# A change to a kernel

A Trainium2 kernel in Tile for eight cores. Each change is traced through the code before it is run; then its result is given, and at the end why.

## The inputs

From the reference program:

~~~python
kernel_name = 'mk_xattn_seq_d2_seqx_r4_04096b'
~~~

The reference program's inputs, by name, type and shape, before any split over the cores:

~~~text
x: bfloat16 [32, 112, 320]
ctx_2048: bfloat16 [32, 375, 512]
fside_S_0: bfloat16 [112]
L0_xattn_Wq: bfloat16 [320, 320]
L0_xattn_Wk: bfloat16 [320, 512]
L0_xattn_Wv: bfloat16 [320, 512]
L0_xattn_Wk_ip: bfloat16 [320, 512]
L0_xattn_Wv_ip: bfloat16 [320, 512]
L0_xattn_Wo: bfloat16 [320, 320]
L0_xattn_bo: bfloat16 [320]
L1_xattn_W_q: bfloat16 [320, 320]
L1_xattn_W_k: bfloat16 [512, 320]
L1_xattn_W_v: bfloat16 [512, 320]
L1_xattn_W_k_ip: bfloat16 [512, 320]
L1_xattn_W_v_ip: bfloat16 [512, 320]
L1_xattn_W_out: bfloat16 [320, 320]
L1_xattn_b_out: bfloat16 [320]
~~~

## The kernel

This version passes the check below.

~~~python
import ml_dtypes
import numpy as np
from concourse import mybir
import concourse.bass as bass
F32 = mybir.dt.float32
BF = mybir.dt.bfloat16
AF = mybir.ActivationFunctionType
ALU = mybir.AluOpType
AX = mybir.AxisListType
I32 = mybir.dt.int32
SH = ("core_a", "core_b", "hbm")
NB, S, C, T, E, H = 4, 112, 320, 375, 512, 20
TXT0, TXT1 = 77, 371
KP = 400
OFF = (0, 128, 192)
OFFQ = (OFF, (0, 128, 256))
ROWS0 = (128, 128, 119)
ROWS1 = (128, 128, 115)
ROWSU = (128, 128, 116)
LIM0 = (4.0 * 60.0) ** 2
LIM1 = (4.0 * 37.0) ** 2
RK0, RX, RV0, RWO, RL1 = 7500.0, 5400.0, 9500.0, 21000.0, 22500.0
RC = (5800.0, 12800.0, 14300.0, 16500.0)
DUE0 = (38400.0, 20500.0, 69000.0, 101300.0)
DUE1 = (53500.0, 74900.0, 111000.0, 125600.0)
EOFF = (20000.0, 16500.0, 24100.0, 2800.0)
SLACK = 130.0
STICK = 1340.0
LEAVE = 860.0
C1 = 8.0 * float(np.log(2.0))
Z1 = 256.0
def input_shard_spec():
    return {"x": (SH, None, None), "ctx_2048": (SH, None, None)}
def _tables():
    p = np.arange(128)
    k = p % 32
    ident = np.eye(128)
    bones = (p[:, None] // 16 == p[None, :] // 16)
    ipm = [((k >= 16 + 4 * b) & (k < 20 + 4 * b)) * 1.0 for b in range(NB)]
    def strip(cols):
        t = np.zeros((128, 72))
        for c, v in cols.items():
            t[:, c] = v
        return t
    mt = (p < 77) * 1.0
    ss = [strip({31: mt, 32: 1 - mt}), strip({32: 1.0}), strip({31: (p == 115), 39: (p == 115)}), strip({31: 1.0})] + [strip({31: m}) for m in ipm] + \
        [strip({31: p < 115})]
    c = np.arange(32)
    def sel(f):
        return np.concatenate([f(k[:, None], c[None, :], g) for g in range(5)], 1) * 1.0
    s0 = sel(lambda r, c, g: r == 2 * g + c // 16)
    s1 = sel(lambda r, c, g: ((r == g) & (c < 16)) | ((r == 8 + g) & (c >= 16)))
    s4 = sel(lambda r, c, g: (r == g) & (c < 16))
    fx = np.zeros((2 + NB, 128, 32))
    fx[0, :, 8], fx[0, :, 9:] = mt, (1 - mt)[:, None]
    fx[1, :, 9:] = 1.0
    for b in range(NB):
        fx[2 + b, :, 4:] = ipm[b][:, None]
    tb = np.concatenate([ident, bones] + ss + [s0, s1, s4] + list(fx), 1).astype(np.float32).astype(ml_dtypes.bfloat16)
    mA = (p // 16 % 2 == 0) * 1.0
    fl = np.where((k >= 8) & (k < 13), 1e-12, 1.0)
    tf = np.stack([mA, 1 - mA, mt, 1 - mt, fl] + [0.25 * m for m in ipm] + ipm, 1)
    return np.ascontiguousarray(tb), np.ascontiguousarray(tf.astype(np.float32))
def kernel(tc, ins, outs):
    nc = tc.nc
    out = outs[0]
    tb_np, tf_np = _tables()
    tb_d = nc.inline_tensor(tb_np)
    tf_d = nc.inline_tensor(tf_np)
    cx = ins["ctx_2048"][:, :, :].rearrange("b t c -> (b t) c")
    xf = ins["x"][:, :, :].rearrange("b t c -> (b t) c")
    pools = []
    def pool(name, bufs=1, psum=False):
        cm = tc.psum_pool(name=name, bufs=bufs) if psum else tc.sbuf_pool(name=name, bufs=bufs)
        pools.append(cm)
        return cm.__enter__()
    shr = pool("shr", 1)
    fix = pool("fix", 1)
    cst = pool("cst")
    wk = pool("wk", 2)
    vp = pool("vp", 2)
    pp = pool("pp", 16)
    kp0 = pool("kp0", 2)
    prp = pool("prp", 6)
    psc = pool("psc", 1, True)
    pacc = pool("pacc", 1, True)
    pgen = pool("pgen", 4, True)
    def ct(shape, dt, name):
        return cst.tile(shape, dt, name=name)
    tb = ct([128, tb_np.shape[1]], BF, "tb")
    tf = ct([128, tf_np.shape[1]], F32, "tf")
    ident, bones = tb[:, 0:128], tb[:, 128:256]
    def strip(i, first):
        o = 256 + 72 * i + 31 - first
        return tb[:, o:o + 32]
    def fixed(i):
        o = 256 + 72 * 9 + 480 + 32 * i
        return tb[:, o:o + 32]
    def selm(i, g):
        o = 256 + 72 * 9 + 160 * i + 32 * g
        return tb[:, o:o + 32]
    def pair_tile(name):
        return shr.tile([128, 2, 4, C], BF, name=name, tag=name)
    ctxT = ct([128, 4, 1536], BF, "ctxT")
    ctxE = ct([128, 4, 16], BF, "ctxE")
    nc.gpsimd.memset(ctxT[:, :, 1500:1536], 0.0)
    def wload(t, src):
        nc.sync.dma_start(out=t, in_=src[:, :].rearrange("(k p) c -> p k c", p=128))
        return t
    e0, e1, e2, e3 = [pair_tile(f"e{i}") for i in range(4)]
    WkT, WkiT, WvT, WviT = e0[:, 0], e0[:, 1], e1[:, 1], e1[:, 0]
    sp, ac = nc.sync, nc.scalar
    xT = ct([128, 3, 448], BF, "xT")
    WqT = ct([128, 3, C], BF, "WqT")
    x_n = ct([S, NB, C], BF, "x_n")
    wq_n = ct([128, 3, C], BF, "wq_n")
    wo_n = ct([128, 3, C], BF, "wo_n")
    bo = ct([128, 3], BF, "bo")
    def wT(t, src):
        sp.dma_start_transpose(t, src[:, :])
    def ctx_piece(a, b):
        sp.dma_start_transpose(ctxT[:, :, a:b], cx[a:b, :])
    def rows320(q, t, src):
        q.dma_start(out=t[:, 0:2, :], in_=src[0:256, :].rearrange("(k p) c -> p k c", p=128))
        q.dma_start(out=t[0:64, 2, :], in_=src[256:320, :])
    ac.dma_start(out=tb[:, 0:128], in_=tb_d[:, 0:128])
    nc.gpsimd.memset(wq_n[64:128, 2, :], 0.0)
    wT(WkT, ins["L0_xattn_Wk"])
    ctx_piece(0, 384)
    ac.dma_start(out=x_n[:], in_=ins["x"][:, :, :].rearrange("b s c -> s b c"))
    rows320(ac, wq_n, ins["L0_xattn_Wq"])
    ac.dma_start(out=tf[:], in_=tf_d[:, :])
    wT(WkiT, ins["L0_xattn_Wk_ip"])
    sp.dma_start(out=tb[:, 128:], in_=tb_d[:, 128:])
    wT(WvT, ins["L0_xattn_Wv"])
    wT(WviT, ins["L0_xattn_Wv_ip"])
    ctx_piece(384, 768)
    ctx_piece(768, 1136)
    ctx_piece(1136, 1488)
    sp.dma_start_transpose(ctxE[:], cx[1484:1500, :])
    nc.vector.tensor_copy(ctxT[:, :, 1488:1500], ctxE[:, :, 4:16])
    rows320(sp, wo_n, ins["L0_xattn_Wo"])
    for i in range(3):
        sp.dma_start(out=bo[:, i:i + 1], in_=ins["L0_xattn_bo"][OFF[i]:OFF[i] + 128].unsqueeze(1))
    Wki1 = wload(e2[:, 0], ins["L1_xattn_W_k_ip"])
    Wk1 = wload(e2[:, 1], ins["L1_xattn_W_k"])
    Wv1 = wload(e3[:, 0], ins["L1_xattn_W_v"])
    Wvi1 = wload(e3[:, 1], ins["L1_xattn_W_v_ip"])
    Wq1 = ct([128, 3, C + 64], BF, "Wq1")
    nc.gpsimd.memset(Wq1[:, :, C:C + 64], 0.0)
    sp.dma_start(out=Wq1[:, 0:2, 0:C], in_=ins["L1_xattn_W_q"][0:256, :].rearrange("(k p) c -> p k c", p=128))
    sp.dma_start(out=Wq1[:, 2, 0:C], in_=ins["L1_xattn_W_q"][192:320, :])
    Wout = ct([128, 5, C], BF, "Wout")
    nc.vector.memset(Wout[:], 0.0)
    for j in range(4):
        sp.dma_start(
            out=Wout[32 * j:32 * j + 16, :, :],
            in_=ins["L1_xattn_W_out"][:, :].rearrange("(g j d) c -> j d g c", j=4, d=16)[j])
    bout = ct([128, C], BF, "bout")
    nc.gpsimd.memset(bout[:], 0.0)
    sp.dma_start(out=bout[0:1, :], in_=ins["L1_xattn_b_out"][:].unsqueeze(0))
    mbc = ct([128, S], BF, "mbc")
    sp.dma_start(out=mbc[:], in_=ins["fside_S_0"][:].unsqueeze(0).broadcast_to([128, S]))
    zeros = ct([128, 512], BF, "zeros")
    nc.vector.memset(zeros[:], 0.0)
    KT1 = ct([128, 3, NB, KP], BF, "KT1")
    nc.gpsimd.memset(KT1[:, :, :, TXT1:KP], 0.0)
    nc.gpsimd.memset(KT1[64:128, 2], 0.0)
    Wk01 = ct([128, 2, 4, 128], BF, "Wk01")
    V1 = ct([128, NB, 3, H, 32], BF, "V1")
    nc.vector.memset(V1[:, :, :, :, 16:32], 0.0)
    U = ct([128, NB, 3, TXT1 + 1], BF, "U")
    nc.gpsimd.memset(U[:, :, :, TXT1:TXT1 + 1], Z1)
    Gip = ct([128, NB, 3, 4], BF, "Gip")
    xTb = ct([128, 3, 448], BF, "xTb")
    x1T = ct([128, 3, 448], BF, "x1T")
    WoT = ct([128, 5, C], BF, "WoT")
    q2 = [ct([128, 3, NB, 2, S], BF, f"q2_{l}") for l in range(2)]
    thr = [ct([128, NB, 3], F32, f"thr{l}") for l in range(2)]
    qmx = [ct([128, NB, 3], F32, f"qmx{l}") for l in range(2)]
    res = ct([S, NB, C], BF, "res")
    def gen():
        return pgen.tile([128, 512], F32, name="gen")
    cnt = [0]
    def evac(o, i, eng=None):
        if eng is None:
            cnt[0] += 1
            eng = "a" if cnt[0] % 2 else "v"
        if eng == "a":
            nc.scalar.activation(o, i, AF.Copy)
        else:
            nc.vector.tensor_copy(o, i)
    def kproj1(b, mc):
        g = gen()
        m = 64 if mc == 2 else 128
        for kc in range(4):
            nc.tensor.matmul(g[0:m, 0:TXT1], Wk1[:, kc, 128 * mc:128 * mc + m], ctxT[:, kc, b * T:b * T + TXT1],
                             start=kc == 0, stop=kc == 3)
        nc.vector.tensor_copy(KT1[0:m, mc, b, 0:TXT1], g[0:m, 0:TXT1])
    def kproj01(dst, b):
        g = gen()
        for t0, t1, i in ((0, TXT0, 0), (TXT0, T, 1)):
            for kc in range(4):
                nc.tensor.matmul(g[:, t0:t1], Wk01[:, i, kc, :], ctxT[:, kc, b * T + t0:b * T + t1], start=kc == 0, stop=kc == 3)
        nc.vector.tensor_copy(dst[64:128, 2, 0:T], g[64:128, 0:T])
        nc.vector.tensor_copy(KT1[0:64, 2, b, 0:TXT1], g[0:64, 0:TXT1])
    def kproj0(dst, b, mc):
        g = gen()
        for t0, t1, W in ((0, TXT0, WkT), (TXT0, T, WkiT)):
            for kc in range(4):
                nc.tensor.matmul(g[:, t0:t1], W[:, kc, OFF[mc]:OFF[mc] + 128], ctxT[:, kc, b * T + t0:b * T + t1],
                                 start=kc == 0, stop=kc == 3)
        nc.vector.tensor_copy(dst[:, mc, 0:T], g[:, 0:T])
    def vproj(W, b, tk):
        g = gen()
        for kc in range(4):
            a = b * T + tk * 128
            nc.tensor.matmul(g[:, 0:C], ctxT[:, kc, a:a + 128], W[:, kc, :], start=kc == 0, stop=kc == 3)
        return g[:, 0:C].rearrange("p (h d) -> p h d", h=H)
    def lim_a(l, b, K):
        m = wk.tile([128, 3], F32, name="mabs")
        nc.vector.tensor_reduce(m[:], K[:, :, 0:T + l], AX.X, ALU.max, apply_absolute_value=True)
        m2 = wk.tile([128, 4], BF, name="m2")
        nc.vector.tensor_tensor(m2[:, 0:3], m[:], m[:], ALU.mult)
        return m2
    def lim_b(l, b, m2):
        g = gen()
        nc.tensor.matmul(g[:, 0:3], bones, m2[:, 0:3], start=True, stop=True)
        r = thr[l][:, b, :]
        nc.vector.tensor_scalar(r, g[:, 0:3], (1.0 / LIM0, 1.0 / LIM1)[l], 1e-20, ALU.mult, ALU.add)
        nc.vector.reciprocal(r, r)
    def q_a(l, b, W, src):
        g = gen()
        for kcs in ((0, 1), (2,)):
            for mc in range(3):
                for kc in kcs:
                    lo = 64 if kc == 2 else 0
                    nc.tensor.matmul(g[:, mc * S:(mc + 1) * S], W[lo:128, kc, OFFQ[l][mc]:OFFQ[l][mc] + 128],
                                     src[lo:128, kc, b * S:(b + 1) * S], start=mc == 0 and kc == 0, stop=kc == 2, skip_group_check=True)
        gq = g[:, 0:3 * S]
        sq = wk.tile([128, 3 * S], BF, name="sq")
        nc.scalar.activation(sq[:], gq, AF.Square)
        qs = wk.tile([128, 3, 2, S], BF, name="qs")
        for e in range(2):
            nc.scalar.activation(qs[:, :, e, :], gq.rearrange("p (m s) -> p m s", m=3), AF.Copy, scale=tf[:, e:e + 1])
        return sq, qs
    def q_b(l, b, sq, qs):
        qn = gen()
        nc.tensor.matmul(qn[:, 0:3 * S], bones, sq[:], start=True, stop=True)
        qv = qn[:, 0:3 * S].rearrange("p (m s) -> p m s", m=3)
        gt = wk.tile([128, 3, S], BF, name="gt")
        nc.vector.tensor_tensor(gt[:], qv, thr[l][:, b, :].unsqueeze(2).broadcast_to([128, 3, S]), ALU.is_le)
        nc.vector.tensor_tensor(q2[l][:, :, b], qs[:], gt[:].unsqueeze(2).broadcast_to([128, 3, 2, S]), ALU.mult)
        nc.vector.tensor_reduce(qmx[l][:, b, :], qv, AX.X, ALU.max)
    G_MC = (0, 0, 1, 1, 2)
    G_R = ((0, 2, 0, 2, 2), (0, 2, 0, 2, 0))
    GO = ((0, 2, 1, 3, 4), (1, 3, 0, 2, 4))
    class Scores:
        def __init__(self, l):
            self.l = l
        def pair(self, b, blks, K):
            ps = psc.tile([128, 2, 512], F32, name="ps")
            p = pp.tile([128, 2, 2, 224], BF, name="p")
            n = len(blks)
            for s, (g, tk) in enumerate(blks):
                mc, r0 = G_MC[g], G_R[self.l][g]
                for r in range(2):
                    lo = 32 * (r0 + r)
                    nc.tensor.matmul(ps[:, r, s * 224:(s + 1) * 224],
                                     K[lo:lo + 32, mc, tk * 128:(tk + 1) * 128],
                                     q2[self.l][lo:lo + 32, mc, b, :, :], start=True, stop=True)
            src = ps[:, :, 0:224 * n].rearrange("p r (s q) -> p s r q", s=n)
            if self.l:
                nc.scalar.activation(p[:, 0:n], src, AF.Exp, scale=0.25, bias=mC1[:])
            else:
                nc.scalar.activation(p[:, 0:n], src, AF.Exp, scale=0.25)
            return [(k, (p, s)) for s, k in enumerate(blks)]
    mC1 = ct([128, 1], F32, "mC1")
    nc.gpsimd.memset(mC1[:], -C1)
    def pv(acc, c0, blocks, rows, stat, first=None, **kw):
        for tk in range(3):
            p, s = blocks[tk]
            n = rows[tk]
            for j in range(4):
                st = tk == 0 if first is None else (first and tk == 0)
                nc.tensor.matmul(acc[32 * j:32 * j + 32, c0:c0 + S], stat(tk, j)[0:n],
                                 p[0:n, s, j // 2, (j % 2) * S:(j % 2 + 1) * S], start=st, stop=tk == 2,
                                 tile_position=(0, 32 * j), skip_group_check=first is not None)
    def spread(i, F, g, o):
        for j in range(4):
            nc.tensor.matmul(o[32 * j:32 * j + 32], selm(i, g)[32 * j:32 * j + 32], F[32 * j:32 * j + 32, :],
                             start=True, stop=True, tile_position=(32 * j, 32 * j))
    def spread_mul(i, F, dst, other, g0, g1):
        n = (g1 - g0) * S
        gx = gen()
        for g in range(g0, g1):
            spread(i, F, g, gx[:, (g - g0) * S:(g - g0 + 1) * S])
        nc.vector.tensor_tensor(dst[:, g0:g1, :], gx[:, 0:n].rearrange("p (g s) -> p g s", s=S), other[:, g0:g1, :], ALU.mult)
    def rsqrt(x, out, name):
        shp = list(x.shape)
        y = wk.tile(shp, F32, name=name + "y")
        t = wk.tile(shp, F32, name=name + "t")
        nc.vector.tensor_scalar(y[:].bitcast(I32), x.bitcast(I32), -0.5, float(0x5F3759DF), ALU.mult, ALU.add)
        for o in (y[:], out):
            nc.vector.scalar_tensor_tensor(t[:], x, -0.5, y[:], ALU.mult, ALU.mult)
            nc.vector.tensor_tensor(t[:], t[:], y[:], ALU.mult)
            nc.vector.scalar_tensor_tensor(o, t[:], 1.5, y[:], ALU.add, ALU.mult)
    wo_e = shr.tile([128, 3, H, 2, 16], BF, name="wo_e", tag="big")
    nc.gpsimd.memset(wo_n[64:128, 2, :], 0.0)
    for cc in range(3):
        nc.gpsimd.tensor_copy(wo_e[:, cc], wo_n[:, cc].rearrange("p (h d) -> p h d", h=H).unsqueeze(2).broadcast_to([128, H, 2, 16]))
    A_, D_, P_ = "act", "dve", "pool"
    class Step:
        def __init__(self, f, pe, posts, deps, due, gen=0, ps=0, take=(), give=(), mode="m"):
            self.mode = mode
            self.f, self.pe, self.posts, self.deps, self.due = f, pe, posts, list(deps), due
            self.use = [("gen", gen), ("ps", ps)]
            self.take, self.give = take, give
            self.done = None
    steps = []
    def add(f, pe, posts=(), deps=(), due=0.0, **kw):
        st = Step(f, pe, list(posts), deps, due, **kw)
        steps.append(st)
        return st
    def at(t):
        st = Step(None, 0, [], [], 0)
        st.done = t
        return st
    SEQ = [[(g, tk) for g in GO[l] for tk in range(3)] for l in range(2)]
    def score_of(i):
        return sorted({k // 2 for k in range(3 * i, 3 * i + 3)})
    RDY = {"k0": at(RK0), "x": at(RX), "v0": at(RV0), "wo": at(RWO), "l1": at(RL1), "ctx": [at(t) for t in RC]}
    def proj0(b, due, st):
        c = [RDY["ctx"][b]]
        def k(mc):
            if mc == 0:
                st["K"] = kp0.tile([128, 3, KP], BF, name="KT0")
                nc.gpsimd.memset(st["K"][:, :, T:KP], 0.0)
                if b:
                    nc.gpsimd.memset(st["K"][0:64, 2, 0:T], 0.0)
            if b and mc == 2:
                kproj01(st["K"], b)
            else:
                kproj0(st["K"], b, mc)
        def v(i):
            if i == 0:
                st["V"] = vp.tile([128, 3, H, 32], BF, name="V0")
                nc.gpsimd.memset(st["V"][:], 0.0)
                nc.scalar.activation(st["V"][:, 0, :, 0:16], vproj(WvT, b, 0), AF.Copy, scale=tf[:, 2:3])
            elif i == 1:
                nc.scalar.activation(st["V"][:, 0, :, 16:32], vproj(WviT, b, 0), AF.Copy, scale=tf[:, 3:4])
            else:
                nc.scalar.activation(st["V"][:, i - 1, :, 16:32], vproj(WviT, b, i - 1), AF.Copy)
        prev = []
        ks = []
        for mc in range(3):
            both = b > 0 and mc == 2
            ks.append(add(lambda mc=mc: k(mc), 780, [(D_, 480)] * (1 + both), c + [RDY["k0"]] + ks[:1] + [k01_step] * both, due - 6000 + 100 * mc, gen=1, take=("kp0",) if mc == 0 else ()))
        la = add(lambda: st.update(m2=lim_a(0, b, st["K"])), 0, [(D_, 1300), (D_, 150)], ks, due - 4500, take=("m2",))
        lb = add(lambda: lim_b(0, b, st["m2"]), 60, [(D_, 130), (D_, 150)], [la], due - 2500, gen=1, give=("m2",))
        qa = add(lambda: st.update(zip(("sq", "qs"), q_a(0, b, WqT, xT))), 550, [(A_, 340), (A_, 430), (A_, 430)], x_steps[b // 2] + wq_steps, due - 4600, gen=1, take=("sq",))
        st["q"] = add(lambda: q_b(0, b, st["sq"], st["qs"]), 180, [(D_, 440), (D_, 440), (D_, 420)], [lb, qa], due - 2000, gen=1, give=("sq",))
        st["k"] = ks
        st["v"] = []
        for i in range(4):
            st["v"].append(add(lambda i=i: v(i), 660, [(A_, 420)], c + [RDY["v0"]] + st["v"][:1], due - 1500 + 1000 * i, gen=1, take=("vp",) if i == 0 else ()))
    def att0(b, due, st, prev):
        d = {}
        q, V = st["q"], st["v"]
        def s(i):
            d.update(sc0.pair(b, SEQ[0][2 * i:2 * i + 2], st["K"]))
        def v(i):
            if i == 0:
                st["A"] = pacc.tile([128, 512], F32, name="accA")
                st["B"] = pacc.tile([128, 512], F32, name="accB")
                st["pvs"] = wk.tile([128, 5, S], BF, name="pvs")
            g = GO[0][i]
            blk = [d[g, tk] for tk in range(3)]
            pv(st["B"], S, blk, ROWS0, lambda tk, j: fixed(min(tk, 1)) if i == 4 else strip(min(tk, 1), 2 * i), first=i == 0)
            if i == 4:
                pv(st["B"], 0, blk, ROWS0, lambda tk, j: st["V"][:, tk, 4 * g + j, :], first=False)
            else:
                pv(st["A"], i * S, blk, ROWS0, lambda tk, j: st["V"][:, tk, 4 * g + j, :])
        def e1():
            st["F"] = wk.tile([128, S], BF, name="F")
            with nc.allow_low_precision(reason="matmul operand"):
                nc.vector.reciprocal(st["F"][:], st["B"][:, S:2 * S])
            st["o0"] = wk.tile([128, 5, S], BF, name="o0")
        def e1b():
            nc.scalar.activation(st["pvs"][:, 0:4, :], st["A"][:, 0:4 * S].rearrange("p (g s) -> p g s", s=S), AF.Copy)
            nc.scalar.activation(st["pvs"][:, 4, :], st["B"][:, 0:S], AF.Copy)
        def e3():
            gx = gen()
            for cc in range(3):
                for i in range(5):
                    nc.tensor.matmul(gx[:, cc * S:(cc + 1) * S], WoT[:, GO[0][i], OFF[cc]:OFF[cc] + 128], st["o0"][:, i, :],
                                     start=i == 0, stop=i == 4)
            nc.vector.tensor_tensor(x1T[:, :, b * S:(b + 1) * S], gx[:, 0:3 * S].rearrange("p (c s) -> p c s", c=3),
                                    xTb[:, :, b * S:(b + 1) * S], ALU.add)
        S_, V_ = [], []
        for i in range(8):
            S_.append(add(lambda i=i: s(i), 230, [(A_, 830 if i < 7 else 480)], [q], due + 1200 * i, ps=1, take=("pp",), mode="s",
                          give=("kp0",) if i == 7 else ()))
        for i in range(5):
            V_.append(add(lambda i=i: v(i), 350, [], [S_[k] for k in score_of(i)] + V + V_[-1:], due + 3600 * i * 0.667 + 3000,
                          mode="v", take=("acc",) if i == 0 else (), give=("vp",) + ("pp",) * 8 if i == 4 else ()))
        e = due + 14000
        f0 = add(e1, 0, [(D_, 850)], [V_[4]], e, take=("ep0",))
        f1 = add(e1b, 0, [(A_, 430), (A_, 170)], [V_[4]], e, give=("acc",))
        f2 = [add(lambda g0=g0, g1=g1: spread_mul(0, st["F"], st["o0"], st["pvs"], g0, g1), 58 * (g1 - g0), [(D_, 130 * (g1 - g0))], [f0, f1], e + 1500, gen=1, mode="t")
              for g0, g1 in ((0, 4), (4, 5))]
        st["x1"] = add(e3, 950, [(D_, 450)], f2 + wo_steps + [xb_step], e + 2000, gen=1, give=("ep0",))
    def x_prep(h, c):
        t = pgen.tile([128, 1024], BF, name="gen")
        for b in range(2):
            nc.tensor.transpose(t[:, b * S:(b + 1) * S], x_n[:, 2 * h + b, OFF[c]:OFF[c] + 128], ident[0:S, 0:S])
        evac(xT[:, c, 2 * h * S:2 * (h + 1) * S], t[:, 0:2 * S])
    def wq_prep(c):
        t = pgen.tile([128, 1024], BF, name="gen")
        for r in range(3):
            nc.tensor.transpose(t[:, 128 * r:128 * r + 128], wq_n[:, r, OFF[c]:OFF[c] + 128], ident)
        evac(WqT[:, c, :], t[:, 0:C])
    def xb_prep():
        for i in range(3):
            nc.gpsimd.tensor_scalar(xTb[:, i, :], xT[:, i, :], bo[:, i:i + 1], None, ALU.add)
    def wo_prep(g):
        t = pgen.tile([128, 1024], BF, name="gen")
        for cc in range(3):
            nc.tensor.transpose(t[:, cc * 128:cc * 128 + 128], wo_e[:, cc, 4 * g:4 * g + 4].rearrange("p h u d -> p (h u d)"), ident)
        evac(WoT[:, g, :], t[:, 0:C])
    ctxS = ct([128, 4, 4, 32], BF, "ctxS")
    Vip = ct([128, C + 16], BF, "Vip")
    rn = ct([128, NB * 4], F32, "rn")
    ones128 = ct([128, 128], BF, "ones128")
    nc.gpsimd.memset(ones128[:], 1.0)
    one_row = ct([128, S], BF, "one_row")
    nc.gpsimd.memset(one_row[:], 0.0)
    nc.gpsimd.memset(one_row[0:1, :], 1.0)
    sc0, sc1 = Scores(0), Scores(1)
    def warm(n):
        g = gen()
        for i in range(n):
            nc.tensor.matmul(g[:, 0:512], zeros[:, 0:128], zeros[:], start=i == 0, stop=i == n - 1)
    def rn_prep():
        sqS = wk.tile([128, 4, NB, 4], BF, name="sqS")
        ipc = ctxT[:, :, 0:1500].rearrange("p k (b t) -> p k b t", b=NB)[:, :, :, TXT1:T]
        nc.vector.tensor_tensor(sqS[:], ipc, ipc, ALU.mult)
        gn = gen()
        for kc in range(4):
            nc.tensor.matmul(gn[:, 0:16], ones128[:], sqS[:, kc].rearrange("p b t -> p (b t)"), start=kc == 0, stop=kc == 3)
        nm = wk.tile([128, 16], F32, name="nm")
        nc.vector.tensor_scalar(nm[:], gn[:, 0:16], 1e-24, None, ALU.max)
        nr = wk.tile([128, 16], F32, name="nr")
        rsqrt(nm[:], nr[:], "nm")
        nc.vector.tensor_scalar(rn[:], nr[:], 0.5, None, ALU.mult)
    def ctxS_prep():
        nc.gpsimd.memset(ctxS[:], 0.0)
        nc.gpsimd.memset(Vip[:, C:C + 16], 0.0)
        for kc in range(4):
            src = ctxT[:, kc, 0:1500].rearrange("p (b t) -> p b t", b=NB)[:, :, TXT1:T].unsqueeze(1).broadcast_to([128, 4, NB, 4])
            nc.gpsimd.tensor_copy(ctxS[:, kc, :, 16:32].rearrange("p j (b t) -> p j b t", b=NB), src)
    def vip_prep():
        g = gen()
        for kc in range(4):
            nc.tensor.matmul(g[:, 0:C], ctxS[:, kc].rearrange("p j c -> p (j c)"), Wvi1[:, kc, :], start=kc == 0, stop=kc == 3)
        nc.scalar.activation(Vip[:, 0:C], g[:, 0:C], AF.Copy)
    def kip_proj():
        g = gen()
        for mc in range(3):
            m = 64 if mc == 2 else 128
            for kc in range(4):
                nc.tensor.matmul(g[0:m, 16 * mc:16 * mc + 16], Wki1[:, kc, 128 * mc:128 * mc + m],
                                 ctxT[:, kc, 0:1500].rearrange("p (b t) -> p b t", b=NB)[:, :, TXT1:T], start=kc == 0, stop=kc == 3)
            nc.vector.tensor_copy(KT1[0:m, mc, :, TXT1 + 1:T + 1], g[0:m, 16 * mc:16 * mc + 16].rearrange("p (b t) -> p b t", b=NB))
    def k01_prep():
        for i, W in enumerate((WkT, WkiT)):
            nc.gpsimd.tensor_copy(Wk01[:, i, :, 0:64], Wk1[:, :, 256:320])
            nc.gpsimd.tensor_copy(Wk01[:, i, :, 64:128], W[:, :, 256:320])
    def proj1(b, due, st, st0):
        c = [RDY["ctx"][b], RDY["l1"]]
        def gram(k):
            g = gen()
            a = b * T + k * 128
            n = T - k * 128
            for kc in range(4):
                nc.tensor.matmul(g[:, 0:n], ctxT[:, kc, a:a + 128], ctxT[:, kc, a:a + n], start=kc == 0, stop=kc == 3)
            m = ROWS1[k]
            nc.vector.tensor_copy(U[:, b, k, k * 128:k * 128 + m], g[:, 0:m])
            nc.vector.tensor_copy(Gip[:, b, k, :], g[:, n - 4:n])
            if k < 2:
                nc.vector.tensor_scalar(U[:, b, k, (k + 1) * 128:TXT1], g[:, 128:n - 4], 2.0, None, ALU.mult)
            nc.gpsimd.tensor_tensor(V1[:, b, k, :, 16 + 4 * b:20 + 4 * b], Gip[:, b, k, :].unsqueeze(1).broadcast_to([128, H, 4]),
                                    rn[:, 4 * b:4 * b + 4].unsqueeze(1).broadcast_to([128, H, 4]), ALU.mult)
        ks = [add(lambda mc=mc: kproj1(b, mc), 770, [(D_, 480)], c, due - 9000 + 100 * mc, gen=1) for mc in range(2 if b else 3)]
        ks += [st0["k"][2]] if b else []
        la = add(lambda: st.update(m2=lim_a(1, b, KT1[:, :, b])), 0, [(D_, 1300), (D_, 150)], ks + [kip_step], due - 5500, take=("m2",))
        lb = add(lambda: lim_b(1, b, st["m2"]), 60, [(D_, 130), (D_, 150)], [la], due - 4000, gen=1, give=("m2",))
        qa = add(lambda: st.update(zip(("sq", "qs"), q_a(1, b, Wq1, x1T))), 550, [(A_, 340), (A_, 430), (A_, 430)], [st0["x1"], RDY["l1"]], due - 4600, gen=1, take=("sq",))
        st["q"] = add(lambda: q_b(1, b, st["sq"], st["qs"]), 180, [(D_, 440), (D_, 440), (D_, 420)], [lb, qa], due - 2500, gen=1, give=("sq",))
        st["v"] = [add(lambda i=i: nc.scalar.activation(V1[:, b, i, :, 0:16], vproj(Wv1, b, i), AF.Copy), 660, [(A_, 420)], c, due - 4000 + 300 * i, gen=1)
                   for i in range(3)]
        st["u"] = [add(lambda k=k: gram(k), 2.05 * (T - 128 * k), [(D_, 200), (D_, 330 - 130 * k), (P_, 400)], c + [rn_step], due - 3500 + 300 * k, gen=1)
                   for k in range(3)]
    def att1(b, due, st, last):
        d = {}
        pr = {}
        def s(i):
            d.update(sc1.pair(b, SEQ[1][2 * i:2 * i + 2], KT1[:, :, b]))
        def v(i):
            if i == 0:
                st["A"] = pacc.tile([128, 512], F32, name="accA")
                st["B"] = pacc.tile([128, 512], F32, name="accB")
                st["pvs"] = wk.tile([128, 5, S], BF, name="pvs")
            g = GO[1][i]
            blk = [d[g, tk] for tk in range(3)]
            if i == 4:
                pv(st["B"], 0, blk, ROWS1, lambda tk, j: V1[:, b, tk, 4 * g + j, :], first=False)
            else:
                pv(st["A"], i * S, blk, ROWS1, lambda tk, j: V1[:, b, tk, 4 * g + j, :])
        def u(i, m):
            g = GO[1][i]
            n = ROWSU[m]
            up = gen()
            for k in range(m + 1):
                p, sl = d[g, k]
                kn = ROWS1[k]
                nc.tensor.matmul(up[0:n, 0:448], U[0:kn, b, k, m * 128:m * 128 + n],
                                 p[0:kn, sl].rearrange("p r q -> p (r q)"), start=k == 0, stop=k == m)
            p, sl = d[g, m]
            t = prp.tile([128, 1, 2, 224], BF, name="pr")
            nc.vector.tensor_tensor(t[0:n, 0], up[0:n, 0:448].rearrange("p (r q) -> p r q", r=2), p[0:n, sl], ALU.mult)
            pr[i, m] = (t, 0)
        def n(i):
            pv(st["B"], 2 * S, [pr[i, m] for m in range(3)], ROWSU, lambda tk, j: strip(8 if tk == 2 else 3, 8 + i), first=i == 0)
            t = pr[i, 2][0]
            for j in range(4):
                nc.tensor.matmul(st["B"][32 * j:32 * j + 32, S:2 * S], strip(2, i)[0:ROWSU[2]], t[0:ROWSU[2], 0, j // 2, (j % 2) * S:(j % 2 + 1) * S],
                                 start=False, stop=True, tile_position=(0, 32 * j), skip_group_check=True)
        def e1():
            zz = wk.tile([128, S], F32, name="zz")
            nc.scalar.activation(zz[:], st["B"][:, S:2 * S], AF.Square, scale=tf[:, 4:5])
            nc.vector.tensor_tensor(zz[:], st["B"][:, 2 * S:3 * S], zz[:], ALU.max)
            st["F"] = wk.tile([128, S], BF, name="F")
            rsqrt(zz[:], st["F"][:], "zr")
            for nm in ("ob", "fu", "pe", "pm", "nu", "o1"):
                st[nm] = wk.tile([128, 5, S], BF, name=nm)
        def e1b():
            nc.scalar.activation(st["pvs"][:, 0:4, :], st["A"][:, 0:4 * S].rearrange("p (g s) -> p g s", s=S), AF.Copy)
            nc.scalar.activation(st["pvs"][:, 4, :], st["B"][:, 0:S], AF.Copy)
        def e3(i0, i1):
            gx = gen()
            for i in range(i0, i1):
                mc, r0 = G_MC[GO[1][i]], G_R[1][GO[1][i]]
                for j in range(4):
                    lo = 32 * (r0 + j // 2)
                    nc.tensor.matmul(gx[32 * j:32 * j + 32, (i - i0) * S:(i - i0 + 1) * S], KT1[lo:lo + 32, mc, b, TXT1 - 15 - 4 * b:TXT1 + 17 - 4 * b],
                                     q2[1][lo:lo + 32, mc, b, j % 2, :], start=True, stop=True, tile_position=(lo, 32 * j))
            w = (i1 - i0) * S
            nc.vector.scalar_tensor_tensor(st["fu"][:, i0:i1, :].rearrange("p g s -> p (g s)"), gx[:, 0:w], tf[:, 5 + b:6 + b],
                                           st["ob"][:, i0:i1, :].rearrange("p g s -> p (g s)"), ALU.mult, ALU.add)
            nc.scalar.activation(st["pe"][:, i0:i1, :], st["fu"][:, i0:i1, :], AF.Exp, scale=tf[:, 9 + b:10 + b])
            nc.vector.scalar_tensor_tensor(st["pm"][:, i0:i1, :], st["pe"][:, i0:i1, :], tf[:, 9 + b:10 + b],
                                           mbc[:].unsqueeze(1).broadcast_to([128, i1 - i0, S]), ALU.mult, ALU.mult)
        def e4():
            z4 = gen()
            for g in range(5):
                for j in range(4):
                    w = fixed(2 + b) if g == 4 else strip(4 + b, g)
                    nc.tensor.matmul(z4[32 * j:32 * j + 32, 0:S], w[32 * j:32 * j + 32], st["pe"][32 * j:32 * j + 32, g, :],
                                     start=g == 0, stop=g == 4, tile_position=(32 * j, 32 * j))
            st["F4"] = wk.tile([128, S], BF, name="F4")
            with nc.allow_low_precision(reason="matmul operand"):
                nc.vector.reciprocal(st["F4"][:], z4[:, 0:S])
        def e5(g0, g1):
            gi = gen()
            for g in range(g0, g1):
                for j in range(4):
                    h = 4 * GO[1][g] + j
                    nc.tensor.matmul(gi[32 * j:32 * j + 32, (g - g0) * S:(g - g0 + 1) * S], Vip[32 * j:32 * j + 32, 16 * h:16 * h + 32],
                                     st["pm"][32 * j:32 * j + 32, g, :], start=True, stop=True, tile_position=(32 * j, 32 * j))
            w = (g1 - g0) * S
            nc.scalar.activation(st["nu"][:, g0:g1, :], gi[:, 0:w].rearrange("p (g s) -> p g s", s=S), AF.Copy)
        def e5b(g0, g1):
            spread_mul(2, st["F4"], st["o1"], st["nu"], g0, g1)
            if not last:
                nc.vector.tensor_tensor(st["o1"][:, g0:g1, :], st["o1"][:, g0:g1, :], st["ob"][:, g0:g1, :], ALU.add)
        def e6a():
            st["go"] = gen()
            for kc in range(3):
                w = 64 if kc == 2 else 128
                nc.tensor.matmul(st["go"][0:S, kc * 128:kc * 128 + w], x1T[:, kc, b * S:(b + 1) * S], ident[:, 128 - w:128],
                                 start=kc == 0, stop=False, skip_group_check=True)
            nc.tensor.matmul(st["go"][0:S, 0:C], one_row[:], bout[:], start=False, stop=False, skip_group_check=True)
            for g in range(5 if last else 0):
                nc.tensor.matmul(st["go"][0:S, 0:C], st["ob"][:, g, :], Wout[:, GO[1][g], :], start=False, stop=False, skip_group_check=True)
        def e6b():
            ov = st["go"][0:S, 0:C]
            for g in range(5):
                nc.tensor.matmul(ov, st["o1"][:, g, :], Wout[:, GO[1][g], :], start=False, stop=g == 4, skip_group_check=True)
            nc.scalar.activation(res[:, b, :], ov, AF.Copy)
        S_, V_, N_ = [], [], []
        for i in range(8):
            S_.append(add(lambda i=i: s(i), 230, [(A_, 830 if i < 7 else 480)], [st["q"]], due + 1900 * i, ps=1, take=("pp",), mode="s"))
        for i in range(5):
            sc = [S_[k] for k in score_of(i)]
            V_.append(add(lambda i=i: v(i), 175, [], sc + st["v"] + st["u"] + V_[-1:] + (N_[:1] if i == 4 else []), due + 3000 + 3200 * i, mode="v", take=("acc",) if i == 0 else ()))
            U_ = [add(lambda i=i, m=m: u(i, m), 235 * (m + 1), [(D_, 560)], sc + st["u"], due + 3300 + 3200 * i + 500 * m, gen=1, take=("prp",)) for m in range(3)]
            N_.append(add(lambda i=i: n(i), 230, [], U_ + N_[-1:] + V_[:1], due + 6500 + 3200 * i, mode="v", give=("prp",) * 3 + (("pp",) * 8 if i == 4 else ())))
        e = due + EOFF[b]
        f0 = add(e1, 0, [(A_, 200), (D_, 300), (D_, 250)] + [(D_, 300)] * 6, [N_[4], V_[4]], e, take=("ep1",))
        f1 = add(e1b, 0, [(A_, 430), (A_, 170)], [N_[4], V_[4]], e, give=("acc",))
        G2 = ((0, 4), (4, 5))
        f2 = [add(lambda g0=g0, g1=g1: spread_mul(1, st["F"], st["ob"], st["pvs"], g0, g1), 58 * (g1 - g0), [(D_, 130 * (g1 - g0))], [f0, f1], e + 1000, gen=1, mode="t")
              for g0, g1 in G2]
        f3 = [add(lambda i0=i0, i1=i1: e3(i0, i1), 60 * (i1 - i0), [(D_, 70 + 117 * (i1 - i0)), (A_, 190 + 95 * (i1 - i0)), (D_, 70 + 117 * (i1 - i0))], f2, e + 2000, gen=1, mode="t")
              for i0, i1 in ((0, 2), (2, 5))]
        f4 = add(e4, 290, [(D_, 850)], f3, e + 3000, gen=1, mode="t")
        f5 = [add(lambda g0=g0, g1=g1: e5(g0, g1), 58 * (g1 - g0), [(A_, 100 + 95 * (g1 - g0))], f3 + [vip_step], e + 3100, gen=1, mode="t") for g0, g1 in G2]
        f6 = [add(lambda g0=g0, g1=g1: e5b(g0, g1), 58 * (g1 - g0), [(D_, (130 if last else 200) * (g1 - g0) + (0 if last else 60))], f5 + [f4], e + 4000, gen=1, mode="t")
              for g0, g1 in G2]
        f7 = add(e6a, 1350 if last else 520, [], f2, e + 3200 if last else e + 5500, take=("go",))
        st["out"] = add(e6b, 830, [(A_, 330)], f6 + [f7], e + 6000, give=("ep1", "go"))
    flag_i = fix.tile([1, 1], mybir.dt.int32, name="flag_i")
    allf = fix.tile([1, 8, 16], BF, name="allf")
    myf = fix.tile([1, 16], BF, name="myf")
    def flags():
        fl = wk.tile([128, 2, NB, 3], F32, name="fl")
        for l in range(2):
            nc.vector.tensor_tensor(fl[:, l], qmx[l][:], thr[l][:], ALU.is_gt)
        fr = wk.tile([128, 1], F32, name="fr")
        nc.vector.tensor_reduce(fr[:], fl[:].rearrange("p l b m -> p (l b m)"), AX.X, ALU.max)
        fb = wk.tile([128, 1], BF, name="fb")
        nc.vector.tensor_copy(fb[:], fr[:])
        g = gen()
        nc.tensor.matmul(g[0:1, 0:128], fb[:], ident, start=True, stop=True)
        nc.vector.tensor_reduce(fr[0:1], g[0:1, 0:128], AX.X, ALU.max)
        nc.vector.tensor_copy(myf[:], fr[0:1].broadcast_to([1, 16]))
    def flags_send():
        with tc.collective(replica_groups=[list(range(8))], shared_outs=[allf[:]], sems=1) as cc:
            (recv,) = cc.sems
            cc.remote_dma_broadcast_einops(allf[:], myf[:], remote_sem=recv, repeat="R p f -> S p R f")
            cc.wait_inc(recv, 16, acquire=[allf[:]])
        fr = wk.tile([1, 1], F32, name="fs")
        nc.vector.tensor_reduce(fr[:], allf[:].rearrange("p r f -> p (r f)"), AX.X, ALU.max)
        nc.vector.tensor_copy(flag_i[:], fr[:])
    wo_steps = [add(lambda g=g: wo_prep(g), 220, [((A_, 400), (D_, 380))[g % 2]], [RDY["wo"]], DUE0[0] + 11000, gen=1) for g in range(5)]
    rn_step = add(rn_prep, 60, [(D_, 2500)], [RDY["ctx"][3]], DUE1[0] - 9000, gen=1)
    kip_step = add(kip_proj, 400, [(D_, 300)], [RDY["ctx"][3], RDY["l1"]], DUE1[0] - 9000, gen=1)
    cs_step = add(ctxS_prep, 0, [(P_, 3000)], [RDY["ctx"][3]], DUE1[0] - 5000)
    k01_step = add(k01_prep, 0, [(P_, 1500)], [RDY["l1"]], DUE0[1] - 9000)
    x_steps = [[add(lambda h=h, c=c: x_prep(h, c), 150, [((A_, 350), (D_, 300))[c % 2]], [RDY["x"]], (-6000.0, 6000.0)[h] + DUE0[0], gen=1) for c in range(3)]
               for h in range(2)]
    wq_steps = [add(lambda c=c: wq_prep(c), 270, [((D_, 400), (A_, 450))[c % 2]], [RDY["x"]], DUE0[0] - 5500, gen=1) for c in range(3)]
    xb_step = add(xb_prep, 0, [(P_, 4200)], x_steps[0] + x_steps[1] + [RDY["wo"]], DUE0[0] + 6500)
    vip_step = add(vip_prep, 660, [(A_, 420)], [cs_step, RDY["l1"]], DUE1[0] + 8000, gen=1)
    s0 = [{} for _ in range(NB)]
    s1 = [{} for _ in range(NB)]
    for b in range(NB):
        proj0(b, DUE0[b], s0[b])
        att0(b, DUE0[b], s0[b], None)
    for b in range(NB):
        proj1(b, DUE1[b], s1[b], s0[b])
        att1(b, DUE1[b], s1[b], b == NB - 1)
    add(flags, 60, [(D_, 700)], [s0[b]["q"] for b in range(NB)] + [s1[b]["q"] for b in range(NB)], DUE1[3] + 9000, gen=1)
    def plan(steps):
        clk = {"pe": 0.0, A_: 0.0, D_: 0.0, P_: 0.0}
        bank = {"gen": [0.0] * 4, "ps": [0.0]}
        tok = {"acc": [0.0], "kp0": [0.0] * 2, "vp": [0.0] * 2, "prp": [0.0] * 6, "pp": [0.0] * 16, "sq": [0.0] * 2, "m2": [0.0] * 2, "ep0": [0.0], "ep1": [0.0] * 2, "go": [0.0]}
        order, mode = [], ""
        users = {}
        left = {}
        ready = []
        for st in steps:
            open_ = {id(x): x for x in st.deps if x.done is None}
            left[id(st)] = len(open_)
            for x in open_:
                users.setdefault(x, []).append(st)
            if not open_:
                ready.append(st)
        while ready:
            best = None
            for st in ready:
                r = max([clk["pe"] if st.pe else 0.0] + [x.done + 110 for x in st.deps])
                ok = True
                for t in set(st.take):
                    k = st.take.count(t)
                    ok = ok and len(tok[t]) >= k
                    if ok:
                        r = max(r, sorted(tok[t])[k - 1])
                if not ok:
                    continue
                for k, n in st.use:
                    if n:
                        r = max(r, sorted(bank[k])[n - 1])
                key = (max(r, clk["pe"] + SLACK), st.due - (STICK if st.mode == mode else LEAVE if mode != "m" and st.mode != "m" else 0) * (st.pe > 0))
                if best is None or key < best[0]:
                    best = (key, r, st)
            assert best, "no step can run"
            _, r, st = best
            ready.remove(st)
            order.append(st)
            t = r + st.pe
            if st.pe:
                t += 109 if st.mode != mode else 0
                mode = st.mode
            if st.pe:
                clk["pe"] = t
            for t_ in st.take:
                tok[t_].remove(min(tok[t_]))
            for e, c in st.posts:
                t = max(t + 110, clk[e]) + c
                clk[e] = t
            st.done = t
            for k, n in st.use:
                for _ in range(n):
                    bank[k].remove(min(bank[k]))
                    bank[k].append(t + 110)
            for t_ in st.give:
                tok[t_].append(t)
            for u in users.get(id(st), []):
                left[id(u)] -= 1
                if not left[id(u)]:
                    ready.append(u)
        assert len(order) == len(steps)
        return order
    with tc.manual_schedule(engines={mybir.EngineType.PE}):
        warm(11)
        for st in plan(steps):
            st.f()
    every = [shr.tile([S, 8, C], BF, name=f"every{b}", tag=f"e{b}") for b in range(NB)]
    def send(src, b):
        with tc.collective(replica_groups=[list(range(8))], shared_outs=[every[b][:]], sems=1) as cc:
            (recv,) = cc.sems
            cc.remote_dma_broadcast_einops(every[b][:], src[:, b, :], remote_sem=recv, repeat="R p f -> S p R f")
            cc.wait_inc(recv, 16, acquire=[every[b][:]])
        nc.sync.dma_start(out=out[:, :, :].rearrange("(r b) s c -> b s r c", b=NB)[b], in_=every[b][:])
    flags_send()
    for b in range(NB):
        send(res, b)
    for cm in reversed(pools[2:]):
        cm.__exit__(None, None, None)
    flag = nc.values_load(flag_i[0:1, 0:1], min_val=0, max_val=1)
    with tc.If(flag > 0):
        exact_path(tc, ins, send, tb_d, tf_d)
    for cm in reversed(pools[:2]):
        cm.__exit__(None, None, None)
def exact_path(tc, ins, send, tb_d, tf_d):
    nc = tc.nc
    pools = []
    def pool(name, bufs=1, psum=False):
        cm = tc.psum_pool(name=name, bufs=bufs) if psum else tc.sbuf_pool(name=name, bufs=bufs)
        pools.append(cm)
        return cm.__enter__()
    cst = pool("x_cst")
    wk = pool("x_wk", 2)
    ps = pool("x_ps", 2, True)
    def ct(shape, name, dt=BF):
        return cst.tile(shape, dt, name="x_" + name)
    def wt(shape, name, dt=BF):
        return wk.tile(shape, dt, name="x_" + name)
    def bank(name="x_g", dt=F32):
        return ps.tile([128, 512], F32, name=name) if dt == F32 else ps.tile([128, 1024], BF, name=name)
    ident = ct([128, 128], "ident")
    nc.sync.dma_start(out=ident[:], in_=tb_d[:, 0:128])
    ones = ct([1, S], "ones")
    nc.gpsimd.memset(ones[:], 1.0)
    mask = ct([S, 1], "mask")
    nc.sync.dma_start(out=mask[:], in_=ins["fside_S_0"][:].unsqueeze(1))
    mask32 = ct([S, 1], "mask32", F32)
    nc.vector.tensor_copy(mask32[:], mask[:])
    def chunks(n):
        return [(k, min(128, n - 128 * k)) for k in range((n + 127) // 128)]
    def load(t, src, n):
        for k, m in chunks(n):
            nc.sync.dma_start(out=t[0:m, k, :], in_=src[128 * k:128 * k + m, :])
        return t
    def transposed(dst, src, r, c):
        for kr, m in chunks(r):
            for kc, n in chunks(c):
                t = bank("x_t", BF)
                nc.tensor.transpose(t[0:n, 0:m], src[0:m, kr, kc * 128:kc * 128 + n], ident[0:m, 0:m])
                nc.vector.tensor_copy(dst[0:n, kc, kr * 128:kr * 128 + m], t[0:n, 0:m])
        return dst
    def w_t(name):
        r, c = ins[name].shape
        nat = wk.tile([128, 3, E], BF, name="x_nat")
        load(nat[:, :, 0:c], ins[name], r)
        return transposed(ct([128, (c + 127) // 128, r], name), nat, r, c)
    def w_n(name):
        r, c = ins[name].shape
        return load(ct([128, (r + 127) // 128, c], name), ins[name], r)
    def row(name):
        t = ct([1, C], name)
        nc.sync.dma_start(out=t[:], in_=ins[name][:].unsqueeze(0))
        return t
    P0, P1 = "L0_xattn_W", "L1_xattn_W_"
    W0 = {n: w_t(P0 + n) for n in ("q", "k", "v", "k_ip", "v_ip", "o")}
    W1 = {n: w_n(P1 + n) for n in ("q", "k", "v", "k_ip", "v_ip", "out")}
    bias = (row("L0_xattn_bo"), row("L1_xattn_b_out"))
    res = ct([S, NB, C], "res")
    def mm(o, lhs, rhs, n):
        cs = chunks(n)
        for k, m in cs:
            nc.tensor.matmul(o, lhs(k, m), rhs(k, m), start=k == 0, stop=k == cs[-1][0])
    def head(W, act, h, n, t0, t1, name):
        g = bank()
        mm(g[0:16, 0:t1 - t0], lambda k, m: W[0:m, k, 16 * h:16 * h + 16], lambda k, m: act[0:m, k, t0:t1], n)
        o = wt([16, T], name)
        nc.vector.tensor_copy(o[:, 0:t1 - t0], g[0:16, 0:t1 - t0])
        return o[:, 0:t1 - t0]
    def natural(W, actT, t0, t1, name):
        o = wt([128, 3, C], name)
        for k, m in chunks(t1 - t0):
            g = bank()
            mm(g[0:m, 0:C], lambda kc, mc: actT[0:mc, kc, t0 + 128 * k:t0 + 128 * k + m], lambda kc, mc: W[0:mc, kc, :], E)
            nc.vector.tensor_copy(o[0:m, k, :], g[0:m, 0:C])
        return o
    def softmax(s, n, scale):
        mx = wt([S, 1], "mx", F32)
        nc.vector.tensor_reduce(mx[:], s, AX.X, ALU.max)
        nc.vector.tensor_scalar(mx[:], mx[:], -scale, None, ALU.mult)
        e = wt([S, T], "e", F32)
        z = wt([S, 1], "z", F32)
        nc.scalar.activation(e[:, 0:n], s, AF.Exp, scale=scale, bias=mx[:], accum_out=z[:])
        nc.vector.reciprocal(z[:], z[:])
        p = wt([S, 1, 384], "p")
        nc.vector.tensor_scalar(p[:, 0, 0:n], e[:, 0:n], z[:], None, ALU.mult)
        return p, transposed(wt([128, 3, S], "pT"), p, S, n)
    def finish_layer(o, W, bias, resid, dst):
        ob = wt([128, 1, C], "ob")
        nc.vector.tensor_copy(ob[0:S, 0], o)
        oT = transposed(wt([128, 3, S], "oT"), ob, S, C)
        g = bank()
        for k, m in chunks(C):
            nc.tensor.matmul(g[0:S, 0:C], oT[0:m, k, :], W[0:m, k, :], start=k == 0, stop=False)
        nc.tensor.matmul(g[0:S, 0:C], ones[:], bias[:], start=False, stop=True)
        nc.vector.tensor_tensor(dst, g[0:S, 0:C], resid, ALU.add)
    for b in range(NB):
        xn = wt([128, 1, C], "xn")
        nc.sync.dma_start(out=xn[0:S, 0, :], in_=ins["x"][b, :, :])
        cn = wt([128, 3, E], "cn")
        load(cn, ins["ctx_2048"][b, :, :], T)
        cT = transposed(wt([128, 4, T], "cT"), cn, T, E)
        xT = transposed(wt([128, 3, S], "xT"), xn, S, C)
        sets = ((0, TXT0, "k", natural(W0["v"], cT, 0, TXT0, "va")), (TXT0, T, "k_ip", natural(W0["v_ip"], cT, TXT0, T, "vb")))
        o = bank("x_o")
        for h in range(H):
            q = head(W0["q"], xT, h, C, 0, S, "q")
            pts = []
            for t0, t1, kn, V in sets:
                k = head(W0[kn], cT, h, E, t0, t1, "k")
                g = bank()
                nc.tensor.matmul(g[0:S, 0:t1 - t0], q, k, start=True, stop=True)
                _, pT = softmax(g[0:S, 0:t1 - t0], t1 - t0, 0.25)
                pts += [(pT[0:m, c, :], V[0:m, c, 16 * h:16 * h + 16]) for c, m in chunks(t1 - t0)]
            for i, (p, V) in enumerate(pts):
                nc.tensor.matmul(o[0:S, 16 * h:16 * h + 16], p, V, start=i == 0, stop=i == len(pts) - 1)
        x1 = wt([128, 1, C], "x1")
        finish_layer(o[0:S, 0:C], W0["o"], bias[0], xn[0:S, 0, :], x1[0:S, 0, :])
        xT = transposed(wt([128, 3, S], "xT"), x1, S, C)
        V = natural(W1["v"], cT, 0, TXT1, "va")
        Vi = natural(W1["v_ip"], cT, TXT1, T, "vb")
        ipn = wt([128, 1, E], "ipn")
        nc.sync.dma_start(out=ipn[0:4, 0, :], in_=ins["ctx_2048"][b, TXT1:T, :])
        sq = wt([S, E], "sq", F32)
        n2 = wt([S, 1], "n2", F32)
        nc.scalar.activation(sq[0:4], ipn[0:4, 0], AF.Square, accum_out=n2[0:4])
        nc.scalar.activation(n2[0:4], n2[0:4], AF.Sqrt)
        nc.vector.tensor_scalar(n2[0:4], n2[0:4], 1e-12, None, ALU.max)
        nc.vector.reciprocal(n2[0:4], n2[0:4])
        nc.vector.tensor_scalar(ipn[0:4, 0], ipn[0:4, 0], n2[0:4], None, ALU.mult)
        ipT = transposed(wt([128, 4, 4], "ipT"), ipn, 4, E)
        G = wt([128, 3, 4], "G")
        for c, m in chunks(TXT1):
            g = bank()
            mm(g[0:m, 0:4], lambda kc, mc: cT[0:mc, kc, 128 * c:128 * c + m], lambda kc, mc: ipT[0:mc, kc, :], E)
            nc.vector.tensor_copy(G[0:m, c, :], g[0:m, 0:4])
        o = bank("x_o")
        for h in range(H):
            q = head(W1["q"], xT, h, C, 0, S, "q")
            k = head(W1["k"], cT, h, E, 0, TXT1, "k")
            ki = head(W1["k_ip"], cT, h, E, TXT1, T, "ki")
            g = bank()
            nc.tensor.matmul(g[0:S, 0:TXT1], q, k, start=True, stop=True)
            _, pT = softmax(g[0:S, 0:TXT1], TXT1, 0.25)
            qs = bank()
            mm(qs[0:S, 0:E], lambda c, m: pT[0:m, c, :], lambda c, m: cn[0:m, c, :], TXT1)
            sq = wt([S, E], "sq", F32)
            n2 = wt([S, 1], "n2", F32)
            nc.scalar.activation(sq[:], qs[0:S, 0:E], AF.Square, accum_out=n2[:])
            nc.scalar.activation(n2[:], n2[:], AF.Sqrt)
            nc.vector.tensor_scalar(n2[:], n2[:], 1e-12, None, ALU.max)
            nc.vector.reciprocal(n2[:], n2[:])
            nc.vector.tensor_scalar(n2[:], n2[:], 2.0, None, ALU.mult)
            g = bank()
            mm(g[0:S, 0:4], lambda c, m: pT[0:m, c, :], lambda c, m: G[0:m, c, :], TXT1)
            g2 = bank()
            nc.tensor.matmul(g2[0:S, 0:4], q, ki, start=True, stop=True)
            fu = wt([S, 4], "fu", F32)
            nc.vector.tensor_scalar(fu[:], g[0:S, 0:4], n2[:], None, ALU.mult)
            nc.vector.tensor_tensor(fu[:], fu[:], g2[0:S, 0:4], ALU.add)
            pi, _ = softmax(fu[:], 4, 0.25)
            nc.vector.tensor_scalar(pi[:, 0, 0:4], pi[:, 0, 0:4], mask32[:], None, ALU.mult)
            piT = transposed(wt([128, 1, S], "piT"), pi, S, 4)
            pts = [(pT[0:m, c, :], V[0:m, c, 16 * h:16 * h + 16]) for c, m in chunks(TXT1)] + [(piT[0:4, 0, :], Vi[0:4, 0, 16 * h:16 * h + 16])]
            for i, (p, v) in enumerate(pts):
                nc.tensor.matmul(o[0:S, 16 * h:16 * h + 16], p, v, start=i == 0, stop=i == len(pts) - 1)
        finish_layer(o[0:S, 0:C], W1["out"], bias[1], x1[0:S, 0, :], res[:, b, :])
    for b in range(NB):
        send(res, b)
    for cm in reversed(pools):
        cm.__exit__(None, None, None)
~~~

## The check

Each version is built for the chip and then run in the instruction-level simulator with its race detector on. The run must end, and the outputs must be finite and agree with the reference within bounds. A version can fail by a data race, a semaphore race, a deadlock, NaN or inf, wrong values, a read of memory that it has not written, or a refusal by the build. The simulator fills memory that was never written with NaN and refuses most reads of bytes that still belong to an earlier tile. Tile gives a tile its slot at its first write; tiles of one tag take their slots in the order in which the code first writes them, while other ready work may be reordered; a deadlock over slots is found when the kernel is built.

## Change 1, to the kernel above

~~~diff
--- before.py
+++ after.py
@@ -297,14 +297,7 @@
             spread(i, F, g, gx[:, (g - g0) * S:(g - g0 + 1) * S])
         nc.vector.tensor_tensor(dst[:, g0:g1, :], gx[:, 0:n].rearrange("p (g s) -> p g s", s=S), other[:, g0:g1, :], ALU.mult)
     def rsqrt(x, out, name):
-        shp = list(x.shape)
-        y = wk.tile(shp, F32, name=name + "y")
-        t = wk.tile(shp, F32, name=name + "t")
-        nc.vector.tensor_scalar(y[:].bitcast(I32), x.bitcast(I32), -0.5, float(0x5F3759DF), ALU.mult, ALU.add)
-        for o in (y[:], out):
-            nc.vector.scalar_tensor_tensor(t[:], x, -0.5, y[:], ALU.mult, ALU.mult)
-            nc.vector.tensor_tensor(t[:], t[:], y[:], ALU.mult)
-            nc.vector.scalar_tensor_tensor(o, t[:], 1.5, y[:], ALU.add, ALU.mult)
+        nc.gpsimd.tensor_scalar(out, x, -0.5, None, ALU.pow)
     wo_e = shr.tile([128, 3, H, 2, 16], BF, name="wo_e", tag="big")
     nc.gpsimd.memset(wo_n[64:128, 2, :], 0.0)
     for cc in range(3):
~~~

### Trace

1. The diff has one hunk, in `rsqrt`. It removes the `y` and `t` tiles (tags `nmy`, `nmt`, `zry`, `zrt` of `wk`) and the seven VectorE instructions: bit trick plus two Newton rounds. It adds `nc.gpsimd.tensor_scalar(out, x, -0.5, None, ALU.pow)`. There are two callers: `rn_prep` (`nm` to `nr`, both [128,16] F32) and layer 1's `e1` (`zz` [128,112] F32 to `st["F"]` [128,112] BF).

2. Are the operands legal for GpSimd? `nm`, `nr`, `zz` and `F` all come from `wk.tile`, so they are SBUF. The Trainium skill's PSUM page bars GpSimd from PSUM only, and no PSUM operand is passed. The kernel already issues `nc.gpsimd.tensor_scalar` in `xb_prep`. The Trainium skill does not say whether `pow` is available there; nothing printed refuses it.

3. Does moving the work to another engine lose an order? `zz` is written by ScalarE and VectorE, read by GpSimd, and `F` is read by TensorE. All are Tile tiles, so Tile generates these semaphores, and `manual_schedule` names only PE. The removed code had no manual wait. Four tags fewer in `wk` only frees space.

4. Does `plan` break? `posts` on `f0` and `rn_step` still charge VectorE, but these are cost estimates that choose an order; dependencies and tokens are the same. The emitted order is unchanged.

5. Caller `rn_prep`, values: `nc.vector.tensor_scalar(nm[:], gn[:, 0:16], 1e-24, None, ALU.max)` puts a floor of 1e-24 under the base. Its power -0.5 is at most 1e12, finite. This caller is safe for any input.

6. Caller `e1`, values: is every base positive over all 128 partitions? `zz` is the maximum of `st["B"][:, 2S:3S]` and the square of `tf[:, 4] * st["B"][:, S:2S]`. Each column is therefore traced by its row r within a 32-row group.

7. Columns 2S:3S are written by `pv(st["B"], 2 * S, ..., strip(8 if tk == 2 else 3, 8 + i), first=i == 0)`. Tables 3 and 8 have only column 31 nonzero, and `strip(i, first)` starts at 31-first, so table column 31 lands in output column `first`. For i=0 that is row 8, for i=2 row 10, for i=4 row 12. The other rows receive products with zero weights. So rows 8..12 hold the quadratic form and rows 0..7 and 13..31 hold exactly 0.

8. Columns S:2S are written by `strip(2, i)`, whose table has columns 31 and 39 nonzero at p==115. These land in rows i and 8+i: rows 0 and 8 for i=0, 2 and 10 for i=2, 4 and 12 for i=4. Rows 5, 6, 7 and 13..31 hold exactly 0.

9. `tf[:, 4]` is `fl`: 1e-12 for r in 8..12, else 1.0. In rows 0..4 the square is the denominator squared, positive. In rows 8..12 the quadratic form is kept above a tiny floor. In rows 5..7 and 13..31 both terms are zero, so `zz` = max(0, 0) = 0. No line adds a floor there.

10. What did the old code make of 0? The integer bits 0 gave y about 1.3e19; t became 0, and each round multiplied by 1.5, leaving about 3e19, finite in bf16. The new code computes 0 to the power -0.5, which is +inf, in 22 of every 32 rows of `F`.

11. Are those rows ever read? `spread` runs `selm(i, g)[32 * j:32 * j + 32]` against `F[32 * j:32 * j + 32, :]`, contracting all 32 rows. With i=1 the table is `s1`, nonzero only at r==g and r==8+g. For g=0 row 5 contributes 0 times inf, which is NaN, to all 32 output rows; for g=2 and g=4 likewise.

12. Does NaN reach an output? `spread_mul(1, st["F"], st["ob"], ...)` multiplies it into `ob`; `ob` feeds `fu`, `o1` and, for the last batch, `Wout` directly. `e6b` copies the sum into `res[:, b, :]`, which `send` delivers. Layer 0 avoids this situation because `fixed` fills columns 9 onward with nonzero sums before its `reciprocal`.

13. Could the exact path hide it? `flags` compares only `qmx` with `thr`, computed before `F`; it does not see the inf. With the flag at 0, `res` stands as sent.

14. Weighing: the inf in `F`, and the NaN from 0 times inf, arise for every batch on every schedule. A refusal of `pow` on GpSimd by the build would come earlier, but no printed line supports it. The forecast is inf in `F` and NaN in the output.

Verdict before the run: it produces NaN or inf (chance of passing: 4 in 100).

### Result

The version was refused by the build.

~~~text
AssertionError: tensor_scalar on nc.gpsimd: op0=pow and op1=bypass must each be one of bypass, add, subtract, mult, max, min, is_equal, is_gt, is_ge, is_le, is_lt, the Pool engine's TENSOR_SCALAR op set (neuron-cc: NCC_IXCG966 "Instruction engine check failed (Pool)"; a bit-vector op pair is a Vector-engine-only form there, NCC_IBIR766). not_equal and the bit-vector ops run on nc.vector.tensor_scalar; divide, pow, mod and abs_max on neither engine's tensor_scalar
~~~

## Trying a fix

The build refuses "tensor_scalar on nc.gpsimd" with op0=pow and op1=bypass. The line is the one the change put into `rsqrt`: `nc.gpsimd.tensor_scalar(out, x, -0.5, None, ALU.pow)`; the op1 it leaves out is the bypass, which is legal. The message places pow on neither engine's tensor_scalar, so moving the line to VectorE would not help. Behind it stands the zero of trace steps 9 to 12: a true power turns it into inf. A repair that keeps the root on GpSimd can form it from listed operations and has to stay finite at zero. Newton rounds of multiplications and one mult-add pair do both. They need a seed, and only the old VectorE bit-pattern line is known to pass, so that one instruction returns. Mending `rsqrt` serves both callers; no other printed line uses `ALU.pow`.

~~~diff
--- before.py
+++ after.py
@@ -298,5 +298,13 @@
         nc.vector.tensor_tensor(dst[:, g0:g1, :], gx[:, 0:n].rearrange("p (g s) -> p g s", s=S), other[:, g0:g1, :], ALU.mult)
     def rsqrt(x, out, name):
-        nc.gpsimd.tensor_scalar(out, x, -0.5, None, ALU.pow)
+        shp = list(x.shape)
+        y = wk.tile(shp, F32, name=name + "y")
+        t = wk.tile(shp, F32, name=name + "t")
+        nc.vector.tensor_scalar(y[:].bitcast(I32), x.bitcast(I32), -0.5, float(0x5F3759DF), ALU.mult, ALU.add)
+        for o in (y[:], out):
+            nc.gpsimd.tensor_tensor(t[:], x, y[:], ALU.mult)
+            nc.gpsimd.tensor_tensor(t[:], t[:], y[:], ALU.mult)
+            nc.gpsimd.tensor_scalar(t[:], t[:], -0.5, 1.5, ALU.mult, ALU.add)
+            nc.gpsimd.tensor_tensor(o, t[:], y[:], ALU.mult)
     wo_e = shr.tile([128, 3, H, 2, 16], BF, name="wo_e", tag="big")
     nc.gpsimd.memset(wo_n[64:128, 2, :], 0.0)
~~~

Every GpSimd operation is now mult or add, on SBUF tiles. For x = 0 the product x*y is 0, so two rounds give 1.5 * 1.5 * 1.3e19, about 3e19, finite in bf16; zero weights then give 0. The four `wk` tags return to the space total that passed. Tile orders the handover between VectorE and GpSimd. The remaining risks are a GpSimd rule on immediates or in-place operands and a changed schedule around `F`; both look small. Chance of passing: 90 in 100.

The patched version passed the check.

The run confirms that the build accepts the mult and add forms on GpSimd and that the outputs agree; it was not run on a chip. The patch cures the fault for the check. It gives up the single instruction: a call now takes one VectorE and eight GpSimd instructions. "Every GpSimd operation is now mult or add" holds inside `rsqrt` only; memsets and `tensor_copy` remain elsewhere. Whether the seed could also move was not tested.

## Why change 1 failed

The deciding rule comes from the message: the builder holds both operations of a GpSimd `tensor_scalar` to a fixed set when the call is made. The first `rsqrt` call made is the one in `rn_prep`, since every step that runs `e1` depends, through the `gram` steps in `st["u"]`, on `rn_step`. Before the change the root ran on VectorE from multiplications and additions, and the GpSimd call in `xb_prep` used an add.

On a chip. The build refuses this version, so no program exists and nothing reaches a chip.

The trace in hindsight. Step 2 went wrong. It took `xb_prep`'s call as support, but that call uses `ALU.add` and shows only that the instruction exists on GpSimd. It then closed with "nothing printed refuses it", an absence of a rule. Step 14 named a refusal and ranked it away for the same reason. The printed code gave a hint, not proof: the kernel before the change uses no pow, writes `rsqrt` as an integer trick with seven VectorE instructions, and in `exact_path` uses `AF.Sqrt` with `nc.vector.reciprocal`.

The row arithmetic in steps 7 to 9 recounts correctly: 5 to 7 and 13 to 31 are 22 zero rows. The inf and NaN that the trace derives from them were never run, since the build stopped first; the patched version keeps `rsqrt` finite at 0. Step 10's value also recounts: about 1.3e19 times 1.5 twice gives about 3e19.

To carry over. When a change gives `nc.gpsimd.tensor_scalar` a new ALU op, check that op against the Pool engine's op set; another call with a different op proves nothing. `pow` is refused on both engines' `tensor_scalar`.
